# A change to a kernel

A Trainium2 kernel in Tile. Each change is traced through the code before it is run; then its result is given, and at the end why.

## The inputs

From the reference program:

~~~python
kernel_name = 'mk_hybrid_d1_jaxref_r8_484a71'
~~~

The reference program's inputs, by name, type and shape:

~~~text
L0_attn_a_x: float32 [4, 256, 512]
L0_attn_a_w_attn: float32 [1536, 512]
L0_attn_a_w_proj: float32 [512, 512]
L0_attn_a_adapter_wte: float32 [10, 512]
L0_attn_a_gating: float32 [1]
L0_attn_b_in_proj_w: float32 [18560, 512]
L0_attn_b_conv_w: float32 [10240, 1, 4]
L0_attn_b_conv_b: float32 [10240]
L0_attn_b_dt_bias: float32 [128]
L0_attn_b_A_log: float32 [128]
L0_attn_b_D: float32 [128]
L0_attn_b_norm_w: float32 [8192]
L0_attn_b_out_w: float32 [512, 8192]
L0_ffn_weight: float32 [512, 512]
L0_ffn_bias: float32 [512]
L0_ffn_centroids: float32 [64, 512]
L0_ffn_assignments: int32 [512]
~~~

## The kernel

This version passes the check below. Parts that the changes do not touch are left out, as marked.

~~~python
from contextlib import ExitStack
import numpy as np
import concourse.bass as bass
import concourse.tile as tile
from concourse import mybir
from concourse._compat import with_exitstack
F32 = mybir.dt.float32
F32R = mybir.dt.float32r
BF16 = mybir.dt.bfloat16
I32 = mybir.dt.int32
U32 = mybir.dt.uint32
AF = mybir.ActivationFunctionType
ALU = mybir.AluOpType
AX = mybir.AxisListType
PSUM = bass.MemoryType.PSUM
DRAM = bass.MemoryType.DRAM
P = 128
B, L, C = 4, 256, 512
NT = B * L
TT = NT // P
KC = C // P
NH, HD = 32, 16
# ... lines 23 to 27 left out
NCL = 64
FH = (NCL + C) // 2
# ... lines 30 to 32 left out
for _name, _w in (
    ("ident", 128), ("neg", 128), ("rot", 128), ("bdk", 2), ("bdv", 128), ("idx", 1), ("tri", 384),
# ... lines 35 to 38 left out
NCOL_KEEP = COLS["ident"][1]
NCOL_ATTN = COLS["bdv"][1]
def constants():
# ... lines 42 to 45 left out
    put("ident", np.eye(P, dtype=np.float32))
    upper = (r[None, :] >= r[:, None]).astype(np.float32)
    put("tri", np.concatenate([upper, np.ones((P, P), np.float32), upper], 1))
    put("neg", np.where(r[None, :] > r[:, None], -1e30, 0.0).astype(np.float32))
    theta = (
        np.float32(1.0)
        / np.float32(10000.0) ** (np.arange(0, HD, 2, dtype=np.float32) / np.float32(HD))
    ).astype(np.float32)
    angle = np.outer(np.arange(L, dtype=np.float32), theta).astype(np.float32)
# ... lines 55 to 59 left out
    put("bdv", (np.arange(80)[:, None] // NA == r[None, :] // HD).astype(np.float32))
# ... lines 61 to 69 left out
):
    nc = tc.nc
    load = nc.sync.dma_start
    keep = ctx.enter_context(tc.tile_pool(name="keep", bufs=1))
    dram = ctx.enter_context(tc.tile_pool(name="dram", bufs=1, space=DRAM))
    x = keep.tile([P, TT, C], F32, name="x")
    con = keep.tile([P, NCOL_KEEP], F32R, name="con")
    ident = con.bitcast(F32)
# ... lines 78 to 81 left out
    stat = ctx.enter_context(tc.tile_pool(name="stat", bufs=4))
    def split(hl, v, engine=nc.vector):
        nc.scalar.copy(hl[0], v)
        engine.tensor_tensor(hl[1], v, hl[0].bitcast(F32), ALU.subtract)
    def mm3(o, ls, rs, first=True, last=True):
        n = len(ls)
        for k in range(n):
            (lh, ll), (rh, rl) = ls[k], rs[k]
# ... lines 90 to 92 left out
    def warmed(o, vs):
        for v in vs:
            nc.tensor.matmul(o[:, : v.shape[1]], ones, v, start=True, stop=True)
    def primed(func):
        r = stat.tile([P, 6], F32, name="primed", tag="st")[:, 0:1]
        tc.keep_in_program_order(nc.scalar.activation(r, ones[:, 0:1], func))
    class Norm:
        def __init__(self, name):
            self.mv = keep.tile([P, TT, 2], F32, name=f"{name}mv")
            self.rstd = keep.tile([P, TT], F32, name=f"{name}rs")
        def stats(self, t, pin=lambda ins: ins):
            st = stat.tile([P, 6], F32, name="st", tag="st")
            pin(nc.vector.bn_stats(st, x[:, t, :]))
            pin(nc.vector.bn_aggr(self.mv[:, t, :], st))
        def root(self, a, b):
            r = self.rstd[:, a:b]
            ins = nc.scalar.activation(r, self.mv[:, a:b, 1], AF.Sqrt, bias=eps)
            nc.vector.reciprocal(r, r)
            return ins.ins
        def shift(self, a, b):
            nc.vector.scalar_tensor_tensor(
                self.mv[:, a:b, 1], self.mv[:, a:b, 0], -1.0, self.rstd[:, a:b], ALU.mult, ALU.mult
            )
        def scale_there(self, t, xn):
            nc.scalar.activation(
                xn, x[:, t, :], AF.Identity, bias=self.mv[:, t, 1:2], scale=self.rstd[:, t : t + 1]
            )
        def scale(self, t, xn):
            nc.vector.tensor_scalar(
                xn, x[:, t, :], self.mv[:, t, 0:1], self.rstd[:, t : t + 1],
                ALU.subtract, ALU.mult,
            )
        def turn(self, xn, tr, xs):
            for k in range(KC):
                nc.tensor.transpose(tr[:, k, :], xn[:, k * P : (k + 1) * P], ident)
            split(xs, tr)
        def turned(self, t, xn, tr, xs):
            self.scale(t, xn)
            self.turn(xn, tr, xs)
    class Feed:
        def __init__(self, name, w1, p2):
            self.norm = Norm(name)
            self.name, self.p2 = name, p2
            t = lambda n, s, d=F32: w1.tile(s, d, name=f"{name}{n}")
            self.bias = t("b", [P, C])
            load(self.bias, ffb.to_broadcast([P, C]))
            idx = t("i", [NCL, 1])
            load(idx, cst[:NCL, COLS["idx"][0] : COLS["idx"][1]])
            asg_i = t("a", [NCL, C], I32)
            load(asg_i, asg.to_broadcast([NCL, C]))
# ... lines 143 to 145 left out
            for k in range(KC):
                r = p2.tile([P, 2, FH], F32, name=f"{name}r", tag="fr")
                load(r, ffw[:, k])
# ... lines 149 to 152 left out
        def tile(self, t, xs, halves):
            p2 = self.p2
            pa, pb = halves
            for j, o in enumerate(halves):
                mm3(o, [[v[:, k, :] for v in xs] for k in range(KC)],
                    [[v[:, k, j, :] for v in self.w] for k in range(KC)])
            small = lambda n, w: p2.tile([P, w], F32, name=f"{self.name}{n}", tag=f"f{n}")
            nm = small("nm", 1)
            nc.vector.tensor_reduce(nm, pa[:, :NCL], AX.X, ALU.max, negate=True)
            nc.vector.tensor_scalar(nm, nm, 10.0, None, ALU.mult)
            e, se = small("e", NCL), small("se", 1)
            nc.scalar.activation(e, pa[:, :NCL], AF.Exp, bias=nm, scale=10.0, accum_out=se)
            nc.vector.reciprocal(se, se)
            hit, sel = small("hit", NCL), small("sel", 1)
            nc.vector.tensor_scalar(hit, e, se, 0.01, ALU.mult, ALU.is_gt)
            nc.vector.tensor_reduce(sel, hit, AX.X, ALU.max)
            nc.vector.tensor_tensor(self.hits, self.hits, hit, ALU.max)
            new = self.new[:, t, :]
            m = FH - NCL
            nc.vector.tensor_tensor(new[:, :m], pa[:, NCL:], self.bias[:, :m], ALU.add)
            nc.vector.tensor_tensor(new[:, m:], pb, self.bias[:, m:], ALU.add)
            nc.vector.scalar_tensor_tensor(new, new, sel, x[:, t, :], ALU.mult, ALU.add)
        def select(self, cnt, rows):
            nc.tensor.matmul(cnt, self.hits, ones, start=True, stop=True)
            csel = self.p2.tile([NCL, P], BF16, name=f"{self.name}c", tag="fc")
            nc.vector.tensor_scalar(csel, cnt, 0.5, None, ALU.is_gt)
            nc.tensor.matmul(rows, csel, self.onehot, start=True, stop=True)
            self.mask = rows.bitcast(U32)
        def take(self, t, pin=lambda ins: ins):
            pin(nc.vector.copy_predicated(x[:, t, :], self.mask, self.new[:, t, :]))
    def attention(later):
        with ExitStack() as es:
            inner = ExitStack()
            pool = lambda name, bufs, **kw: es.enter_context(tc.tile_pool(name=name, bufs=bufs, **kw))
            w1 = pool("a_w", 1)
# ... lines 188 to 196 stand in the diff
            rot = col("rot").rearrange("p (c f s d) -> p c f s d", c=2, f=2, s=2)
            identb = w1.tile([P, P], BF16, name="identb")
            negb = w1.tile([P, P], BF16, name="negb")
            gate_s = w1.tile([P, 1], F32, name="gate_s")
            wp_s = [w1.tile([P, KC, C], F32R, name=f"wp{j}") for j in range(2)]
            norm = Norm("a")
            def weights(w, src, tag, engine):
                for k in range(0, KC, 2):
                    r = p2.tile([P, 2, C], F32, name="ar", tag=tag)
                    load(r, src[:, k : k + 2, :])
                    for j in range(2):
                        split([v[:, k + j, :] for v in w], r[:, j, :], engine)
            def normed(norm, t):
                xn = p1.tile([P, C], F32, name="axn", tag="axn")
                tr = ps.tile([P, KC, P], F32, name="tr", tag="m")
                xs = [p2.tile([P, KC, P], F32R, name=f"axs{j}", tag=f"axs{j}") for j in range(2)]
                norm.turned(t, xn, tr, xs)
                return xs
            def projected(xs, w, where):
                pq = where[0].tile([P, C], F32, name="pq", tag=where[1])
                mm3(pq, [[v[:, k, :] for v in xs] for k in range(KC)],
                    [[v[:, k, :] for v in w] for k in range(KC)])
                return pq
            def rotated(pq, c, f, name):
                pv = pq.rearrange("p (h d) -> p h d", h=NH)
                cos, sin = (
                    rot[:, c, f, s, :].unsqueeze(1).to_broadcast([P, NH, HD]) for s in range(2)
                )
                t1 = p2.tile([P, NH, HD], F32, name="t1", tag="t1")
                nc.vector.tensor_tensor(t1, pv, cos, ALU.mult)
                t2 = p1.tile([P, NH, HD], F32, name="t2", tag="t2")
                hd = HD // 2
                nc.vector.tensor_tensor(t2[:, :, :hd], pv[:, :, hd:], sin[:, :, :hd], ALU.mult)
                nc.vector.tensor_tensor(t2[:, :, hd:], pv[:, :, :hd], sin[:, :, hd:], ALU.mult)
                r = p2.tile([P, NH, HD], F32, name=name, tag=name)
                nc.gpsimd.tensor_tensor(r, t1, t2, ALU.add)
                return r
            NS = 2
            stacks = [[w1.tile([P, 8, 4, HD], F32R, name=f"st{f}{i}") for i in range(NS)] for f in range(2)]
            for f in range(2):
                for v in stacks[f]:
                    nc.gpsimd.memset(v.bitcast(F32), 0.0)
# ... lines 239 to 247 stand in the diff
                    st[:n, :, LO[f], :], src, st[:n, :, 0, :].bitcast(F32), ALU.subtract
                )
                return st.rearrange("p h s d -> p (h s d)")
            wte_s = p1.tile([P, 2, C], F32, name="wte_s", tag="ya")
            wte_s = wte_s.rearrange("p c f -> p (c f)")[:, : KC * 80].rearrange("p (k a) -> p k a", k=KC)
            wt = [p1.tile([P, KC, 80], F32R, name=f"wt{j}") for j in range(2)]
            AW = 8 * NA
            akbd = w1.tile([P, 17 * AW], F32R, name="akbd")
            nc.gpsimd.memset(akbd.bitcast(F32), 0.0)
            def adapter_weights():
                pk = ps.tile([80, C], F32, name="pk", tag="m")
                mm3(pk, [[v[:, k, :] for v in wt] for k in range(KC)],
                    [[v[:, k, :] for v in wk_s] for k in range(KC)])
                ak = p2.tile([80, NH, HD], F32, name="ak", tag="t1")
                bdk = col("bdk")[:20].unsqueeze(1).unsqueeze(3).to_broadcast([20, NH // 2, 2, HD])
                nc.vector.tensor_tensor(
                    ak[:20].rearrange("p (b e) d -> p b e d", e=2),
# ... lines 265 to 271 stand in the diff
                    o = akbd[:, 4 * q * AW : (4 * q + 5) * AW].rearrange("p (j w) -> p j w", j=4)
                    nc.scalar.copy(o[:, :, : 2 * NA], tr)
            avbd = w1.tile([80, 4, P], F32, name="avbd")
            def adapter_values():
                pv = ps.tile([80, C], F32, name="pv", tag="m")
                mm3(pv, [[v[:, k, :] for v in wt] for k in range(KC)],
                    [[v[:, k, :] for v in wv_s] for k in range(KC)])
                nc.vector.tensor_tensor(
                    avbd,
                    pv.rearrange("p (s c) -> p s c", s=4),
# ... lines 282 to 290 stand in the diff
                xs = []
                for c in range(2):
                    xs.append(normed(norm, 2 * b + c))
                    yield
                    for f, w in ((0, wq_s), (1, wk_s)):
# ... lines 296 to 302 stand in the diff
                for f in range(2):
                    o = p2.tile([P, 4, L], F32R, name=f"pc{f}", tag=f"pc{f}")
                    for c in range(2):
                        s = stacked(qk[b, c, f][:, q * 8 : q * 8 + 8, :], f)
                        tr = ps.tile([P, 4, P], F32R, name="trp", tag="m")
                        for j in range(4):
                            nc.tensor.transpose(tr[:, j, :], s[:, j * P : (j + 1) * P], con)
                        cs = slice(c * P, (c + 1) * P)
                        nc.scalar.copy(o[:, :, cs], tr) if f else nc.vector.tensor_copy(o[:, :, cs], tr)
                    out.append(o)
                turned_[b, q] = out
            def adapter_scores(b, q):
                pa = ps.tile([AW, L], F32, name="pa", tag="m")
                for j in range(4):
                    n = (4 * q + j) * AW
                    nc.tensor.matmul(
                        pa, akbd[:, n : n + AW], turned_[b, q][0][:, j, :], start=(j == 0), stop=(j == 3)
                    )
                sa = p1.tile([AW, 4, P], F32, name="sa", tag="paT").rearrange("p s i -> p (s i)")[:, :L]
                nc.scalar.copy(sa, pa)
                tr = ps.tile([P, 2, AW], F32, name="tra", tag="m")
                for c in range(2):
                    nc.tensor.transpose(tr[:, c, :], sa[:, c * P : (c + 1) * P], ident[:AW, :AW])
                nc.scalar.copy(
# ... lines 327 to 410 stand in the diff
                sc = st["as"].rearrange("p c h a -> p (c h) a")
                wide = lambda v: v.unsqueeze(2).to_broadcast([P, 2 * NH, NA])
                nm = p1.tile([P, 2 * NH], F32, name="anm")
                nc.vector.tensor_reduce(nm, sc, AX.X, ALU.max, negate=True)
                nc.gpsimd.tensor_tensor(sc, sc, wide(nm), ALU.add)
                nc.scalar.activation(sc, sc, AF.Exp, scale=float(4.0 / np.sqrt(np.float32(C))))
                sa = p1.tile([P, 2 * NH], F32, name="asum")
                nc.vector.tensor_reduce(sa, sc, AX.X, ALU.add)
                nc.vector.reciprocal(sa, sa)
                nc.vector.tensor_scalar(sa, sa, gate_s, None, ALU.mult)
                nc.gpsimd.tensor_tensor(sc, sc, wide(sa), ALU.mult)
                yield
                for c in range(2):
                    pt = ps.tile([80, 4, P], F32, name="pt", tag="m")
                    for s in range(4):
                        h = c * NH + s * 8
                        nc.tensor.transpose(
                            pt[:, s, :], sc[:, h : h + 8, :].rearrange("p h a -> p (h a)"), ident
                        )
                    paT = p1.tile([80, 4, P], F32, name="paT", tag="paT")
                    nc.scalar.copy(paT, pt)
                    pa = ps.tile([P, C], F32, name="pya", tag="m")
# ... lines 433 to 437 left out
                    nc.scalar.copy(st["ya"][:, c, :], pa)
                    yield
            def closed(b, k):
                st = state[b]
                y = st["y"][:, :, k * P : (k + 1) * P]
                nc.vector.tensor_tensor(y, y, st["ya"][:, :, k * P : (k + 1) * P], ALU.add)
                tr = ps.tile([P, L], F32, name="try2", tag="m")
                for c in range(2):
                    nc.tensor.transpose(tr[:, c * P : (c + 1) * P], y[:, c, :], ident)
                split([v[:, k, :] for v in st["yT"]], tr)
            def ended(b):
                st = state.pop(b)
                pos = []
                for c in range(2):
                    pos.append(ps.tile([P, C], F32, name="po", tag="m"))
                    cs = slice(c * P, (c + 1) * P)
                    mm3(pos[c], [[v[:, k, cs] for v in st["yT"]] for k in range(KC)],
                        [[v[:, k, :] for v in wp_s] for k in range(KC)])
                for c, po in enumerate(pos):
                    t = 2 * b + c
                    ins = nc.vector.tensor_tensor(x[:, t, :], x[:, t, :], po, ALU.add)
                    if t == TT - 1:
                        tc.keep_in_program_order(ins)
                    if feed is None:
                        continue
                    feed.norm.stats(t)
                    feed.norm.root(t, t + 1)
                    if b < B - 1:
                        slow.append(fed(feed, t))
                    else:
                        late[t] = p2.tile([P, C], F32, name="axn", tag="t1")
                        feed.norm.scale(t, late[t])
                for t, xn in late.items():
                    tr = ps.tile([P, KC, P], F32, name="tr", tag="m")
                    xs = [p2.tile([P, KC, P], F32R, name=f"axs{j}", tag=f"axs{j}") for j in range(2)]
                    feed.norm.turn(xn, tr, xs)
                    late[t] = xs
            def fed(f, t):
                xs = normed(f.norm, t)
                yield
                f.tile(t, xs, [ps.tile([P, FH], F32, name="pd", tag="m") for _ in range(2)])
                yield
            xv = x_in.rearrange("(t p) c -> p t c", p=P)
            load(x[:, 0, :], xv[:, 0, :])
            load(x[:, 1, :], xv[:, 1, :])
            cs = p2.tile([P, NH, HD], F32, name="cs", tag="t1").rearrange("p h d -> p (h d)")
            load(cs[:, :P], cst[:, :NCOL_KEEP])
            nc.vector.tensor_copy(con, cs[:, :P])
            warmed(ps.tile([P, C], F32, name="warm", tag="m"), [ones] * 10)
            wpool = inner.enter_context(tc.tile_pool(name="a_p", bufs=1))
            wq_s, wk_s, wv_s = (
# ... lines 489 to 493 left out
            weights(wq_s, wq, "pc0", nc.vector)
            load(acon, cst[:, NCOL_KEEP:NCOL_ATTN])
            weights(wk_s, wk, "pc1", nc.vector)
            weights(wv_s, wv, "pc0", nc.gpsimd)
            load(x[:, 2:TT, :], xv[:, 2:TT, :])
            load(gate_s, gating.to_broadcast([P, 1]))
            load(wte_s, wte)
            nc.gpsimd.tensor_copy(identb, ident)
            nc.gpsimd.tensor_copy(negb, col("neg"))
            for _ in prepared(0):
                pass
            for t in range(2, TT):
                norm.stats(t)
            norm.root(2, TT)
            weights(wp_s, wproj, "pc1", nc.gpsimd)
            jobs, slow = [], []
            def adapter():
                split(wt, wte_s)
                adapter_weights()
                adapter_scores(0, 0)
# ... lines 514 to 555 stand in the diff
                        for v in (1, 2)
                    ))
                    for t in range(4):
# ... lines 559 to 570 stand in the diff
            for t, xs in late.items():
                feed.tile(t, xs, [ps_s.tile([P, FH], F32, name="pd", tag="sc") for _ in range(2)])
            return feed
    def mixer(feed, later):
        with ExitStack() as es, ExitStack() as inner:
            pool = lambda name, bufs, **kw: es.enter_context(tc.tile_pool(name=name, bufs=bufs, **kw))
            inside = lambda name, bufs, **kw: inner.enter_context(tc.tile_pool(name=name, bufs=bufs, **kw))
            freed = {"reuse_waits": "tile"}
            w0 = pool("m0", 1, **freed)
            po_ = pool("mo", 2, **freed)
            ps = pool("m_m", 2, space=PSUM, **freed)
            w1 = inside("m1", 1, **freed)
            pw = inside("mw", 3, **freed)
            es_y, es_p = ExitStack(), ExitStack()
            ps_y = es_y.enter_context(tc.tile_pool(name="m_y", bufs=1, space=PSUM, side="right", **freed))
            ps_p = es_p.enter_context(tc.tile_pool(name="m_p", bufs=2, space=PSUM, **freed))
            NW = win.shape[0]
            raws, pieces = {}, {}
            xs = [w1.tile([P, KC, NT], F32R, name=f"mx{i}") for i in range(2)]
            def fetch(i):
                if i < NW and i not in raws:
                    raws[i] = pw.tile([P, KC, P], F32, name="wr", tag="wr", bufs=3)
                    load(raws[i], win[i])
            def prepare(i):
                for n in range(i, i + 3):
                    fetch(n)
                if i < NW and i not in pieces:
                    pieces[i] = [pw.tile([P, KC, P], F32R, name=f"w{j}", tag=f"w{j}") for j in range(2)]
                    split(pieces[i], raws.pop(i), nc.gpsimd if i < 5 else nc.vector)
            def project(w, pp, cols):
                mm3(pp[:, cols], [[v[:, k, :] for v in w] for k in range(KC)],
                    [[v[:, k, cols] for v in xs] for k in range(KC)])
            wdt_s = pw.tile([P, KC, P], F32, name="wdt_s", tag="wr", bufs=3)
            load(wdt_s, wdt)
            wd = [pw.tile([P, KC, P], F32R, name=f"wd{i}", tag=f"w{i}") for i in range(2)]
            split(wd, wdt_s, nc.gpsimd)
            tri = w1.tile([P, 3 * P], F32, name="tri")
            load(tri, cst[:, COLS["tri"][0] : COLS["tri"][1]])
            dtb_s = w1.tile([P, 1], F32, name="dtb_s")
            load(dtb_s, dtb)
            a_s = w1.tile([P, 1], F32, name="a_s")
            load(a_s, alog)
            nc.scalar.activation(a_s, a_s, AF.Exp)
            nc.vector.tensor_scalar(a_s, a_s, -1.0, None, ALU.mult)
            prepare(0)
            prepare(1)
            cw_s = w1.tile([P, NB + 2 * G, 4], F32, name="cw_s")
            load(cw_s, cw)
            cb_s = w1.tile([P, NB + 2 * G], F32, name="cb_s")
            load(cb_s, cb)
            nw_s = w0.tile([P, NB], F32, name="nw_s")
            load(nw_s, nw)
            dh = w1.tile([P, NB], F32, name="dh")
            load(dh, dskip)
            mnorm = Norm("m")
            feed.select(
                ps.tile([NCL, P], F32, name="cnt", tag="m"),
                ps_y.tile([P, B * L], F32, name="msk", tag="pyy")[:, :C],
            )
            first = [ps_p.tile([P, NT], F32, name="pp", tag="pp") for _ in range(2)]
            xns = {}
            def normalised(p):
                quarter = lambda j, n: project((wd, pieces[0])[j], first[j], slice(n * L, (n + 1) * L))
                if p > 0:
                    quarter(0, p - 1)
                if p < B:
                    for t in (2 * p, 2 * p + 1):
                        tr = ps.tile([P, KC, P], F32, name="tr", tag="m")
                        mnorm.turn(xns.pop(t), tr, [v[:, :, t * P : (t + 1) * P] for v in xs])
                if p > 0:
                    quarter(1, p - 1)
            for p in range(B):
                pin = {"pin": tc.keep_in_program_order} if p else {}
                ts = (2 * p, 2 * p + 1)
                if p == 0:
# ... lines 646 to 649 left out
                    for t in ts:
# ... lines 651 to 654 left out
                        warmed(ps.tile([P, C], F32, name="warm", tag="m"), [x[:, t, :]])
# ... lines 656 to 667 left out
            normalised(B - 1)
            normalised(B)
            later.close()
            p2 = inside("m2", 2, **freed)
            cumd = dram.tile([H, NT], F32, name="cumd")
            col_t = w1.tile([P, H, B, 3], F32, name="col_t")
            dt_t = w1.tile([P, TT, H], F32, name="dt_t")
            pp = first[0]
            reset = p2.tile([P, NT], F32, name="reset", tag="sq")[:, :512]
            nc.gpsimd.memset(reset, 1.0)
            nc.gpsimd.memset(reset.rearrange("p (c i) -> p c i", i=P)[:, :, 0:1], 0.0)
            hs = [slice(half * 512, half * 512 + 512) for half in range(2)]
# ... lines 680 to 682 left out
            vs, es2, lgs, ss = dtile("dv", 0), dtile("de", 0), dtile("dl", 1), dtile("dsr", 1)
            for v, e, h in zip(vs, es2, hs):
                nc.scalar.activation(v, pp[:, h], AF.Identity, bias=dtb_s)
                nc.vector.scalar_tensor_tensor(e, v, -1.0, v, ALU.mult, ALU.min)
            for e in es2:
                nc.scalar.activation(e, e, AF.Exp)
            for e, lg in zip(es2, lgs):
                nc.scalar.activation(lg, e, AF.Ln, bias=ones[:, 0:1])
            for s, e in zip(ss, es2):
                nc.vector.tensor_scalar(s, e, 1.0 / 3.0, -0.5, ALU.mult, ALU.add)
                nc.vector.tensor_tensor(s, s, e, ALU.mult)
                nc.vector.scalar_tensor_tensor(s, s, 1.0, e, ALU.add, ALU.mult)
            dts, das, cums = dtile("ddt", 0), dtile("dda", 1), dtile("dcum", 0)
            for s, e, lg, v, dt, da, cum, h in zip(ss, es2, lgs, vs, dts, das, cums, hs):
# ... lines 697 to 700 left out
                nc.vector.tensor_scalar(da, dt, 0.0, a_s, ALU.max, ALU.mult)
                nc.vector.tensor_tensor_scan(cum, reset, da, 0.0, ALU.mult, ALU.add)
                load(cumd[:, h], cum)
            for half in range(2):
                cum, dt = cums[half], dts[half]
                qs = slice(half * 4, half * 4 + 4)
                bs = slice(half * 2, half * 2 + 2)
# ... lines 708 to 710 left out
                nc.vector.tensor_tensor(
                    suf, fst[:, :, P - 1 : P].to_broadcast([P, 2, P]), fst, ALU.subtract
                )
                tr = ps.tile([P, 4, P], F32, name="trd", tag="m")
                for q in range(4):
                    nc.tensor.transpose(tr[:, q, :], cum[:, q * P : (q + 1) * P], ident)
                tv = tr.rearrange("p (b c) h -> p b c h", b=2)
                for c in range(2):
                    nc.scalar.activation(
                        col_t[:, :, bs, c].rearrange("p h b -> p b h"), tv[:, :, c, :],
                        AF.Copy, scale=(-1.0, 1.0)[c],
                    )
                tr = ps.tile([P, 2, P], F32, name="trs", tag="m")
                for q in range(2):
                    nc.tensor.transpose(tr[:, q, :], suf[:, q, :], ident)
                nc.scalar.copy(col_t[:, :, bs, 2].rearrange("p h b -> p b h"), tr)
                tr = ps.tile([P, 4, P], F32, name="trd", tag="m")
                for q in range(4):
                    nc.tensor.transpose(tr[:, q, :], dt[:, q * P : (q + 1) * P], ident)
                nc.scalar.activation(dt_t[:, qs, :], tr, AF.Relu)
            silus = []
            def conv(pp, ch, tag, bufs):
# ... lines 733 to 736 left out
                av = acc.rearrange("p (b t) -> p b t", b=B)
# ... lines 738 to 746 left out
            def scores(bt, ct):
                gm = p2.tile([P, B, 3, P], F32, name="gm", tag="gm")
                for b in range(B):
                    pg = ps.tile([P, 3, P], F32, name="pg", tag="m")
                    k0, k1 = bt[:, b * L : b * L + P], bt[:, b * L + P : (b + 1) * L]
                    q1 = ct[:, b * L + P : (b + 1) * L]
                    nc.tensor.matmul(
                        pg[:, 0:2, :].rearrange("p s i -> p (s i)"), k0, ct[:, b * L : (b + 1) * L],
                        start=True, stop=True,
                    )
                    nc.tensor.matmul(pg[:, 2, :], k1, q1, start=True, stop=True)
                    nc.vector.tensor_tensor(gm[:, b], pg, tri.rearrange("p (s i) -> p s i", s=3), ALU.mult)
                return gm
            def rows(h):
# ... lines 761 to 763 left out
            def differences(h, r):
# ... lines 765 to 771 left out
                nc.gpsimd.affine_select(
                    rv[:, :, 0, :], rv[:, :, 0, :], pattern=[[0, B], [1, P]],
                    compare_op=ALU.is_ge, fill=-1e30, base=0, channel_multiplier=-1,
# ... lines 775 to 783 left out
            def turned(n, x2):
                xd = p2.tile([P, TT, P], F32, name="xd", tag="xd", bufs=1)
                for half in range(2):
                    yield xd
                    hs = slice(half * 4, half * 4 + 4)
                    tr = ps.tile([P, 4, P], F32, name="trx", tag="m")
# ... lines 790 to 799 left out
            def product(xd, es2):
                py = ps_y.tile([P, B, L], F32, name="pyy", tag="pyy")
# ... lines 802 to 875 left out
            at = {v: i for i, v in enumerate(order)}
            def projected(kind, n):
                i = at[kind, n]
                prepare(i + 1)
                prepare(i + 2)
                w = pieces.pop(i)
                if i == 0:
                    return first[1]
                pp = (
                    ps_y.tile([P, NT], F32, name="pp", tag="pyy") if (kind, n) == ("g", 0)
                    else ps_p.tile([P, NT], F32, name="pp", tag="pp")
                )
                for half in range(2):
                    project(w, pp, slice(half * 512, half * 512 + 512))
                return pp
# ... lines 891 to 897 left out
            for i in range(NB + 1):
# ... lines 899 to 901 left out
                if 1 <= i <= NB:
                    m = i - 1
                    px2, gt, xd, em = stage.pop(m)
                    py = product(xd, em)
# ... lines 906 to 965 left out
            turned_ = {}
            def fed(t):
                where = (ps_o, "po") if t == TT - 1 else (ps_d, "pd")
                feed.tile(
                    t, turned_.pop(t), [where[0].tile([P, FH], F32, name="pd", tag=where[1]) for _ in range(2)]
                )
            for t in range(TT):
# ... lines 973 to 983 left out
                tr = ps.tile([P, KC, P], F32, name="tr", tag="m")
                turned_[t] = [f2.tile([P, KC, P], F32R, name=f"gxs{j}", tag=f"gxs{j}", bufs=3) for j in range(2)]
# ... lines 986 to 1053 left out
~~~

## The check

Each version is built for the chip and then run in the instruction-level simulator with its race detector on. The run must end, and the outputs must be finite and agree with the reference within bounds. A version can fail by a data race, a semaphore race, a deadlock, NaN or inf, wrong values, a read of memory that it has not written, or a refusal by the build. The simulator fills memory that was never written with NaN and refuses most reads of bytes that still belong to an earlier tile. Tile gives a tile its slot at its first write; tiles of one tag take their slots in the order in which the code first writes them, while other ready work may be reordered; a deadlock over slots is found when the kernel is built. The race detector takes semaphore waits and drains, with what follows from them, as order. Queue order serves between TensorE's matmuls and transposes, except in the row-tile case below; on another engine it does not order a compute instruction's write after an earlier compute instruction's read, whatever the distance. It also counts as data races, when nothing orders them, two engines on one PSUM bank and 32-partition quadrant, reads included; two matmuls from different row tiles of one tiling mode into one bank and quadrant; and two Pool instructions in which different Q7 cores both read or both write the same 16 partitions, the cores being counted from each operand's start partition. A wait on an engine's compute instruction covers its earlier compute instructions. Most reads of SBUF or PSUM bytes last written under another tensor's name are refused, padding included.

## Change 1, to the kernel above

~~~diff
--- before.py
+++ after.py
@@ -188,9 +188,8 @@
             p1 = pool("a1", 1)
             p2 = pool("a2", 2)
             p3 = pool("a3", 3)
-            ps = pool("a_m", 2, space=PSUM)
-            ps_s = pool("a_s", 3, space=PSUM)
-            ps_t = pool("a_t", 2, space=PSUM)
+            ps = pool("a_m", 3, space=PSUM)
+            ps_s = pool("a_s", 4, space=PSUM)
             ps_y = pool("a_y", 1, space=PSUM)
             acon = w1.tile([P, NCOL_ATTN - NCOL_KEEP], F32, name="acon")
             col = lambda name: acon[:, COLS[name][0] - NCOL_KEEP : COLS[name][1] - NCOL_KEEP]
@@ -239,9 +238,10 @@
             turn_at = [0, 0]
             HI = (slice(0, 2), slice(0, 3, 2))
             LO = (2, 1)
-            def stacked(src, f, n=P):
-                st = stacks[f][turn_at[f] % NS]
-                turn_at[f] += 1
+            def stacked(src, f, n=P, of=None):
+                of = f if of is None else of
+                st = stacks[of][turn_at[of] % NS]
+                turn_at[of] += 1
                 v = src.unsqueeze(2)
                 nc.scalar.copy(st[:n, :, HI[f], :], v.to_broadcast([n, 8, 2, HD]))
                 nc.gpsimd.tensor_tensor(
@@ -265,7 +265,7 @@
                     pk[:20].rearrange("p (b e d) -> p b e d", e=2, d=HD), bdk, ALU.mult,
                 )
                 for q in range(4):
-                    s = stacked(ak[:20, q * 8 : q * 8 + 8, :], 1, 20)
+                    s = stacked(ak[:20, q * 8 : q * 8 + 8, :], 1, 20, 0)
                     tr = ps.tile([P, 4, 2 * NA], F32, name="tra", tag="m")
                     for j in range(4):
                         nc.tensor.transpose(tr[:, j, :], s[:20, j * P : (j + 1) * P].bitcast(F32), ident[:20, :20])
@@ -282,9 +282,12 @@
                     col("bdv")[:80].unsqueeze(1).to_broadcast([80, 4, P]),
                     ALU.mult,
                 )
-            vs = [w1.tile([P, 2, C + HD], F32, name=f"av{i}") for i in range(2)]
+            VW = HD + 1
+            vs = [w1.tile([P, 2, NH * VW + HD], F32, name=f"av{i}") for i in range(2)]
             for v in vs:
-                nc.gpsimd.memset(v[:, :, C:], 0.0)
+                nc.gpsimd.memset(v, 1.0)
+            for v in stacks[1]:
+                nc.gpsimd.memset(v[:, :, 3, 0:1].bitcast(F32), 1.0)
             qk, turned_ = {}, {}
             def prepared(b):
                 where = (ps, "m") if b else (ps_s, "sc")
@@ -296,7 +299,10 @@
                         qk[b, c, f] = rotated(projected(xs[c], w, where), c, f, f"r{f}{c}")
                         yield
                 for c in range(2):
-                    nc.scalar.copy(vs[b % 2][:, c, :C], projected(xs[c], wv_s, where))
+                    nc.scalar.copy(
+                        vs[b % 2][:, c, : NH * VW].rearrange("p (h d) -> p h d", d=VW)[:, :, :HD],
+                        projected(xs[c], wv_s, where).rearrange("p (h d) -> p h d", d=HD),
+                    )
                     yield
             def pieces(b, q):
                 out = []
@@ -327,84 +333,118 @@
                     state[b]["as"][:, :, q * 8 : q * 8 + 8, :].rearrange("p c h a -> p c (h a)"), tr
                 )
             state = {}
+            NMW = 72
             def begin(b):
                 state[b] = {
                     "as": p2.tile([P, 2, NH, NA], F32, name="as"),
-                    "rs": p2.tile([P, 2, NH], F32, name="rs"),
                     "y": p1.tile([P, 2, C], F32, name="y"),
                     "ya": p1.tile([P, 2, C], F32, name="ya", tag="ya"),
                     "yT": [p1.tile([P, KC, L], F32R, name=f"yT{j}") for j in range(2)],
                 }
-            def scores(b, u):
-                qT, kT = turned_[b, u // 2]
-                rs = state[b]["rs"]
-                es_ = [p2.tile([P, 4, (c + 1) * P], F32, name=f"e{c}", tag=f"e{c}") for c in range(2)]
-                for c in range(2):
-                    n = (c + 1) * P
-                    for pr in range(2):
-                        rows = slice(64 * pr, 64 * pr + 64)
-                        sc = ps_s.tile([P, 2, L], F32, name="sc", tag="sc")
-                        for j in range(2):
-                            blk = (u % 2) * 2 + j
-                            nc.tensor.matmul(
-                                sc[:, j, :], qT[rows, blk, c * P : (c + 1) * P], kT[rows, blk, :],
-                                start=(j == 0), stop=False,
-                            )
+            def tops(b, q):
+                qT, kT = turned_[b, q]
+                nm = p2.tile([P, 2, NMW], F32, name="nmx", tag="nmx")
+                def banks(parts):
+                    made = []
+                    for c, js in parts:
+                        n = (c + 1) * P
+                        pair = [
+                            ps_s.tile([P, len(js), n], F32, name="sc", tag="sc") for _ in range(2)
+                        ]
+                        for i, j in enumerate(js):
+                            for pr in range(2):
+                                rows = slice(64 * pr, 64 * pr + 64)
+                                nc.tensor.matmul(
+                                    pair[pr][:, i, :], qT[rows, j, c * P : (c + 1) * P], kT[rows, j, :n],
+                                    start=(i == 0), stop=False,
+                                )
+                        made += [(c, js, pr, sc) for pr, sc in enumerate(pair)]
+                    for c, js, pr, sc in made:
+                        n = (c + 1) * P
                         nc.tensor.matmul(
-                            sc[:, :, n - P : n], identb, negb.unsqueeze(1).to_broadcast([P, 2, P]),
+                            sc[:, :, n - P :], identb, negb.unsqueeze(1).to_broadcast([P, len(js), P]),
                             start=False, stop=True,
                         )
-                        nm = p3.tile([P, 2], F32, name="nmx", tag="nmx")
-                        nc.vector.tensor_reduce(nm, sc[:, :, :n], AX.X, ALU.max, negate=True)
-                        for j in range(2):
-                            h = 4 * u + 2 * j + pr
-                            nc.scalar.activation(
-                                es_[c][:, 2 * j + pr, :], sc[:, j, :n], AF.Exp,
-                                bias=nm[:, j : j + 1], accum_out=rs[:, c, h : h + 1],
+                        at = pr * 4 + js[0]
+                        nc.vector.tensor_reduce(
+                            nm[:, c, at : at + len(js)], sc, AX.X, ALU.max, negate=True
+                        )
+                banks([(1, (0, 1)), (1, (2, 3))])
+                yield
+                banks([(0, (0, 1, 2, 3))])
+                tr = ps.tile([NMW, 2, P], F32, name="trm", tag="m")
+                for c in range(2):
+                    nc.tensor.transpose(tr[:, c, :], nm[:, c, :], ident)
+                mT = p2.tile([8, 2, P], F32R, name="mT", tag="mT")
+                nc.scalar.copy(mT, tr[:8])
+                for pr in range(2):
+                    load(
+                        qT[64 * pr + 48 : 64 * pr + 49].bitcast(F32),
+                        mT[4 * pr : 4 * pr + 4].rearrange("p c i -> p (c i)").bitcast(F32),
+                    )
+                yield
+            def numerators(b, q):
+                qT, kT = turned_.pop((b, q))
+                e = es_[b, q] = [p3.tile([P, 3, 4, P], F32, name="e", tag="e") for _ in range(2)]
+                def banks(k, js):
+                    pair = [
+                        ps_s.tile([P, len(js), (2 - k) * P], F32, name="st", tag="sc") for _ in range(2)
+                    ]
+                    for i, j in enumerate(js):
+                        for pr in range(2):
+                            rows = slice(64 * pr, 64 * pr + 64)
+                            nc.tensor.matmul(
+                                pair[pr][:, i, :], kT[rows, j, k * P : (k + 1) * P], qT[rows, j, k * P :],
+                                start=(i == 0), stop=(i == len(js) - 1),
                             )
-                return es_
-            def turn(es_):
-                e0, e1 = (
-                    p2.tile([P, 4, (2 - c) * P], F32, name=f"eT{c}", tag=f"eT{c}") for c in range(2)
-                )
-                for src, k, dst in (
-                    (es_[0], 0, e0[:, :, :P]), (es_[1], 0, e0[:, :, P:]), (es_[1], 1, e1)
-                ):
-                    pt = ps_t.tile([P, 4, P], F32, name="ptr", tag="pt")
-                    for j in range(4):
-                        nc.tensor.transpose(pt[:, j, :], src[:, j, k * P : (k + 1) * P], ident)
-                    nc.scalar.copy(dst, pt) if k else nc.vector.tensor_copy(dst, pt)
-                return e0, e1
-            def weigh(b, u, eT):
-                v = vs[b % 2]
-                py = ps_y.tile([P, L], F32, name="py", tag="py")
-                for j in range(4):
-                    h = 4 * u + j
-                    nc.tensor.matmul(
-                        py[32 * j : 32 * j + 32, :], v[:, 0, h * HD : h * HD + 32], eT[0][:, j, :],
-                        start=True, stop=False,
+                    for pr, sc in enumerate(pair):
+                        js_ = slice(js[0], js[-1] + 1)
+                        if k == 0:
+                            to = e[pr][:, 0::2, js_, :].rearrange("p s j i -> p j s i")
+                            sc = sc.rearrange("p j (s i) -> p j s i", s=2)
+                        else:
+                            to = e[pr][:, 1, js_, :]
+                        nc.scalar.activation(to, sc, AF.Exp)
+                banks(0, (0, 1))
+                banks(0, (2, 3))
+                yield
+                banks(1, (0, 1, 2, 3))
+                for pr in range(2):
+                    v = e[pr][:, 0:2].rearrange("p s j i -> p (s j) i")
+                    nc.gpsimd.affine_select(
+                        v, v, pattern=[[0, 8], [1, P]],
+                        compare_op=ALU.is_ge, fill=0.0, base=0, channel_multiplier=-1,
                     )
-                for j in range(4):
-                    h = 4 * u + j
-                    nc.tensor.matmul(
-                        py[32 * j : 32 * j + 32, P:], v[:, 1, h * HD : h * HD + 32], eT[1][:, j, :],
-                        start=False, stop=True,
-                    )
-                ys = p2.tile([P, L], F32, name="ys")
+                yield
+            def weigh(b, q):
+                v, e = vs[b % 2], es_.pop((b, q))
+                py = ps_y.tile([P, 2, L], F32, name="py", tag="py")
+                for u in range(2):
+                    for k in range(2):
+                        for j in range(4):
+                            h = 8 * q + 4 * u + j
+                            w = e[j % 2][:, :, 2 * u + j // 2, :]
+                            nc.tensor.matmul(
+                                py[32 * j : 32 * j + 32, u, k * P :], v[:, k, h * VW : h * VW + 32],
+                                w[:, 1] if k else w[:, 0::2], start=(k == 0), stop=(k == 1),
+                            )
+                ys = p2.tile([P, 2, L], F32, name="ys")
                 nc.scalar.copy(ys, py)
                 return ys
-            def gathered(b, u, ys):
-                tr = ps.tile([P, 2, 4, 32], F32, name="try", tag="m")
+            def gathered(b, q, ys):
+                tr = ps.tile([P, 2, 2, 4, 32], F32, name="try", tag="m")
                 for c in range(2):
-                    nc.tensor.transpose(
-                        tr[:, c].rearrange("p h d -> p (h d)"), ys[:, c * P : (c + 1) * P], ident
-                    )
+                    for u in range(2):
+                        nc.tensor.transpose(
+                            tr[:, c, u].rearrange("p h d -> p (h d)"), ys[:, u, c * P : (c + 1) * P], ident
+                        )
                 st = state[b]
-                ry = p2.tile([P, 2, 4], F32, name="ry")
-                nc.vector.reciprocal(ry, st["rs"][:, :, 4 * u : 4 * u + 4])
+                ry = p2.tile([P, 2, 8], F32, name="ry")
+                tv = tr.rearrange("p c u h d -> p c (u h) d")
+                nc.vector.reciprocal(ry.unsqueeze(3), tv[:, :, :, HD : HD + 1])
                 nc.vector.tensor_tensor(
-                    st["y"][:, :, 64 * u : 64 * u + 64].rearrange("p c (h d) -> p c h d", h=4),
-                    tr[:, :, :, :HD], ry.unsqueeze(3).to_broadcast([P, 2, 4, HD]), ALU.mult,
+                    st["y"][:, :, P * q : P * q + P].rearrange("p c (h d) -> p c h d", h=8),
+                    tv[:, :, :, :HD], ry.unsqueeze(3).to_broadcast([P, 2, 8, HD]), ALU.mult,
                 )
             def adapted(b):
                 st = state[b]
@@ -514,42 +554,54 @@
                 yield
                 adapter_values()
                 yield
-            n = B * 8
-            es_, eTs, yss = {}, {}, {}
+            n = B * 4
+            es_, yss = {}, {}
             feed, late = None, {}
+            def aside(k):
+                for j in list(jobs):
+                    if next(j, 0) == 0:
+                        jobs.remove(j)
+                for _ in range(k):
+                    if slow and next(slow[0], 0) == 0:
+                        slow.pop(0)
             for i in range(n + 3):
+                top = iter(())
                 if i < n:
-                    b, u = divmod(i, 8)
-                    if u == 0:
+                    b, q = divmod(i, 4)
+                    if q == 0:
                         begin(b)
-                        pieces(b, 0)
                         if i == 0:
+                            pieces(b, 0)
                             jobs.append(adapter())
                         if b + 1 < B:
                             jobs.append(prepared(b + 1))
-                    if u == 6:
+                    if q == 3:
                         jobs.append(adapted(b))
-                    es_[i] = scores(b, u)
-                    if u % 2 == 0 and i > 0:
-                        adapter_scores(b, u // 2)
-                if 1 <= i <= n:
-                    eTs[i - 1] = turn(es_.pop(i - 1))
+                    top = tops(b, q)
+                num = numerators(*divmod(i - 1, 4)) if 1 <= i <= n else iter(())
+                next(top, 0)
+                next(num, 0)
+                aside(1)
+                next(top, 0)
+                next(num, 0)
                 if 2 <= i <= n + 1:
-                    b, u = divmod(i - 2, 8)
-                    yss[i - 2] = weigh(b, u, eTs.pop(i - 2))
+                    yss[i - 2] = weigh(*divmod(i - 2, 4))
+                aside(2)
+                if 0 < i < n:
+                    adapter_scores(b, q)
                 if 3 <= i:
-                    b, u = divmod(i - 3, 8)
-                    gathered(b, u, yss.pop(i - 3))
-                    if u == 6:
+                    bq = divmod(i - 3, 4)
+                    gathered(*bq, yss.pop(i - 3))
+                    if bq[1] == 2:
                         for k in range(3):
-                            closed(b, k)
-                    if u == 7:
-                        closed(b, 3)
-                        ended(b)
-                if i < n and i % 2 == 0 and (i // 2) % 4 < 3:
-                    b, u = divmod(i, 8)
-                    pieces(b, u // 2 + 1)
-                if i == n - 8:
+                            closed(bq[0], k)
+                    if bq[1] == 3:
+                        closed(bq[0], 3)
+                        ended(bq[0])
+                aside(1)
+                if i + 1 < n:
+                    pieces(*divmod(i + 1, 4))
+                if i == n - 4:
                     inner.close()
                     feed = Feed("f", *(
                         later.enter_context(tc.tile_pool(name=f"f{v}", bufs=v, side="right", reuse_waits="tile"))
@@ -559,12 +611,6 @@
                         feed.norm.stats(t)
                     feed.norm.root(0, 4)
                     slow += [fed(feed, t) for t in range(4)]
-                for j in list(jobs):
-                    if next(j, 0) == 0:
-                        jobs.remove(j)
-                for _ in range(2):
-                    if slow and next(slow[0], 0) == 0:
-                        slow.pop(0)
             for j in slow:
                 for _ in j:
                     pass
~~~

### Trace

1. The hunks, in order.
- Pools: `ps` 2→3, `ps_s` 3→4, `ps_t` removed, `ps_y` stays 1.
- `stacked` takes `of`, which picks the stack set apart from the hi/lo layout `f`.
- `adapter_weights` calls `stacked(..., 1, 20, 0)`.
- `vs` becomes `[P, 2, NH * VW + HD]` with VW=17, memset to 1.0. Element 0 of slot 3 in `stacks[1]` becomes 1.0.
- `prepared` scatters V into the 17-wide groups.
- `scores` and `turn` become `tops` (tags `nmx`, `mT`, `sc`, `m`, plus a DMA into `qT`) and `numerators` (tag `e`, `p3`). `weigh` and `gathered` cover 8 heads, and `rs` goes.
- The main loop has 16 groups, three `aside` calls per trip, and a moved `adapter_scores`.

2. PSUM totals. Before: 2+3+2+1 = 8 banks. After: 3+4+1 = 8. Tiles: `[P,2,256]` and `[P,4,128]` are 2 KiB; `py` `[P,2,256]` is 2 KiB; `try` is 2·2·4·32 = 512 words, 2 KiB; `trm` is `[72,2,128]`, 1 KiB. All fit one bank.

3. Row layout of `qT` and `kT`. A head has 4·16 = 64 transposed rows, so slot 3 begins at row 48. `kT` row 64·pr+48 is 1 from the new memset, which `stacked` leaves alone because f=1 writes slots 0, 2 and 1. The DMA target `qT[64 * pr + 48 ...]` is the matching row. Source `mT[4pr:4pr+4]` is [4, 256] in order (j, i), and the target is [1, 4, 256] in the same order, with partitions only in dim 0. The element counts agree; whether the builder takes the differing ranks is not shown.

4. Does row 48 spoil `adapter_scores`, which contracts all 128 rows? `akbd` comes from `stacked(..., 1, 20, 0)`, whose slot 3 stays 0, so its rows 48 and 112 are zero. The next f=0 use rewrites slots 0, 1 and 2 of `stacks[0]`. This closes while row 48 is finite.

5. Row tiles in `tops` and `numerators`. pr=0 uses rows 0–63 and pr=1 rows 64–127, each into its own `pair[pr]` bank, as the Trainium skill's PSUM page asks for different row tiles. `start=(i == 0)` clears the bank once; later blocks find clear bits and overwrite disjoint columns. The full-height mask matmul follows. No conflict here.

6. `nm` in `tops`. `nm = p2.tile([P, 2, NMW], ...)` has 72 columns per c. The only writer is `nm[:, c, at : at + len(js)]` with `at = pr * 4 + js[0]`. For c=1, at is 0, 4, 2, 6 with length 2; for c=0, 0 and 4 with length 4. Columns 0..7 are written for each c; 8..71 have no writer. Then `nc.tensor.transpose(tr[:, c, :], nm[:, c, :], ident)` reads all 72. Does something else fill them? There is no memset on `nm`, and the tag `nmx` holds only this tile. At i=0 the PE reads 64 columns per c that were never written. Only `tr[:8]` is copied on, so the bad rows 8..71 do not reach `mT`, yet the read stands.

7. `weigh`. The last head: h·17+32 = 527+32 = 559 ≤ 560. Column 16 of each group is 1, so row HD of the quadrant holds the sum. k=0 uses e slots 0 and 2 (both query blocks), k=1 slot 1. `affine_select` over slots 0:2 keeps i ≥ p, which is causal. The start for u=1 clears bits after u=0 has ended, and the data stays. Closes.

8. Tag `e`: two tiles per group, 3 slots. In trip i, `numerators(i-1)` makes tiles 3 and 4 while both tiles of i-2 await `weigh(i-2)`, written later. Is that a cycle? The second tile's exp waits for `weigh(i-2)`, which needs only `vs`, its finished `e` and `py`; `py` needs the earlier `ys` copy. None of them needs the new exp, and ready work may move ahead. No cycle is evident.

9. `prepared(b+1)` and `vs`. Its V copies are the 7th and 8th `next`. With three per trip the 7th falls in trip 4b+2, after `weigh` of (b-1, 3) in trip 4b+1. It is complete before `pieces` for b+1 at the end of trip 4b+3. `pc0` and `pc1` hold i-1 and i, and `pieces(i+1)` comes after `numerators(i-1)`. Closes.

10. `adapted` against `adapter_scores`. Trip i=3 (b=0, q=3): `if q == 3:` appends `adapted(0)`. Then `aside(1)` runs `next(j, 0)` on every job. `adapted` begins `st = state[b]`, `sc = st["as"].rearrange(...)`, `nc.vector.tensor_reduce(nm, sc, AX.X, ALU.max, negate=True)`, with no yield before it. The reduce covers all 32 heads of both c.

11. Who wrote them? `adapter_scores(0,0)` came from the adapter job in trip 0, (0,1) in trip 1, (0,2) in trip 2. `adapter_scores(0,3)`, which writes heads 24..31, stands in trip 3 at `if 0 < i < n: adapter_scores(b, q)`, after `aside(1)` and `aside(2)`. Before the change it came at u=6, ahead of the jobs loop. So the reduce, the add, the Exp and, in `aside(2)`, the first transposes use bytes not yet written. Tile derives order from the written sequence, so it keeps this wrong order and does not mend it. For b=0 and b=1 both slots of `as` are fresh in heads 24..31.

12. SBUF space. `e0`, `e1`, `eT0`, `eT1` took 2·(2+4+4+2) = 24 KiB; `e` takes 3·6 = 18 KiB, and `ys`, `nmx`, `mT` add about 5 KiB. No growth of note.

13. Weighing. Two reads lack writers on every schedule: `nm` columns 8..71 in trip 0, met first, and `as` heads 24..31 in trip 3. The first stays in unused rows. Both are reads of never-written memory. The forecast is a failure by an unwritten read, with a NaN report as the nearest alternative.

Verdict before the run: it reads memory that it has not written, or goes out of bounds (chance of passing: 3 in 100).

### Result

The version read memory that it had not written, or went out of bounds.

~~~text
RuntimeError: Attempt to read data for sbuf tensor as_355 (id: 70) accessed memory that's partially uninitialized
~~~

## Trying a fix

Steps 10 and 11 found this: `as_355` is the `as` tile that `adapted(b)` reduces before `adapter_scores(b, 3)` fills heads 24 to 31. The scores call must precede `aside(1)`. Step 6 names the same slip in `nm`, so `NMW` becomes 8, the width actually written.

~~~diff
--- before.py
+++ after.py
@@ -334,5 +334,5 @@
                 )
             state = {}
-            NMW = 72
+            NMW = 8
             def begin(b):
                 state[b] = {
@@ -582,4 +582,6 @@
                 next(top, 0)
                 next(num, 0)
+                if 0 < i < n:
+                    adapter_scores(b, q)
                 aside(1)
                 next(top, 0)
@@ -588,6 +590,4 @@
                     yss[i - 2] = weigh(*divmod(i - 2, 4))
                 aside(2)
-                if 0 < i < n:
-                    adapter_scores(b, q)
                 if 3 <= i:
                     bq = divmod(i - 3, 4)
~~~

Heads 24 to 31 are now written before `adapted` reads them, and every column of `nm` that the transpose reads has a writer. `turned_[b, q]` and `akbd` exist at the new place, and row 48 of `qT` is still zero or meets zero weights. No tile grows. The remaining risks are a slot deadlock from the changed order of tag `m` and a fault in the row DMA or the numerics that the first message hid. Chance of passing: 77 in 100.

The patched version passed the check.

The run confirms the patch in build and simulator; it was not run on a chip. Moving `adapter_scores(b, q)` cures the fault. It gives up only that call's later place, after `weigh`. By the code, appending `adapted(b)` below the old place of the call would be another mend (not run). The try calls the `nm` read "the same slip", which it is not: heads 24 to 31 of `as` had a writer that stood too late, and columns 8 to 71 of `nm` had none. The `NMW` hunk was not tested alone, so its need is not proven: the first run's refusal named `as`, not `nm`.

## Why change 1 failed

The check refuses a read of unwritten bytes such as this one of `as`. Tile takes its dependencies from the order of the code, so it keeps a reader that is written ahead of its writer. Before the change, `adapter_scores(b, u // 2)` at u=6 preceded the loop over `jobs`. From the code, a chip would be harmed too (not run): leftover bytes would enter the softmax of heads 24..31 and go on to `ya`.

The trace in hindsight. The forecast was right; steps 10 and 11 decided it. Step 13 ranks falsely: "`nm` columns 8..71 in trip 0, met first". The reported tensor is `as`. Its "Two reads lack writers" holds for `nm` alone; step 11 rightly names the later writer of `as`.

Step 6 recounts correctly: 8 of 72 columns per c are written. The first run did not report that read, although trip 0 comes before trip 3; the printed code does not show why. The patched version no longer makes it, so its pass leaves the question open.

The pass settles, for the build and simulator, step 3's open doubt about the DMA's ranks and step 8's "No cycle is evident" about the `e` slots. The sums in steps 2, 9 and 12 recount correctly.

To carry over. When a loop over generator jobs is moved or split into several calls, list what each job reads in each piece between its yields and check that every slice's writer is issued earlier, in an earlier trip or above the call in the same one, above all in the trip that appends the job.
